# PSUM bank sharing between the routed and shared-expert paths in the expert phase: order of PE writes per step and the gate before the final add

A Trainium2 kernel in raw Bass, reviewed for correctness before it was run.

## The reference

~~~python
import numpy as np
import jax
import jax.numpy as jnp
def _softmax(x, axis=-1):
    return jax.nn.softmax(x, axis=axis)
def _gelu(x):
    return jax.nn.gelu(x, approximate=True)
def _silu(x):
    return jax.nn.silu(x)
def _sigmoid(x):
    return jax.nn.sigmoid(x)
def _layernorm(x, axis=-1, eps=1e-05):
    m = jnp.mean(x, axis=axis, keepdims=True)
    v = jnp.var(x, axis=axis, keepdims=True)
    return (x - m) / jnp.sqrt(v + eps)
def _scatter_add(tgt, idx, src, axis=0):
    return tgt.at[idx].add(src)
def _segment_sum(src, seg, n):
    return jax.ops.segment_sum(src, seg, n)
kernel_name = 'mk_seq_preln_d1_jaxref_r8_515cb0'
def setup_inputs(seed: int=0):
    np.random.seed(seed)
    _w = jnp.asarray
    def _L0_attn_setup():
        import jax, jax.numpy as jnp
        import numpy as np
        N_EMBD = 256
        N_QHEAD = 16
        N_KVHEAD = 4
        GROUP = N_QHEAD // N_KVHEAD
        HEAD_D = N_EMBD // N_QHEAD
        KV_DIM = N_EMBD // GROUP
        B, T = (2, 256)
        ROPE_BASE = 10000.0
        def _apply_rope(u):
            d = u.shape[-1]
            t = u.shape[2]
            i = jnp.arange(1, d // 2 + 1, dtype=jnp.float32)
            thetas = ROPE_BASE ** (-2.0 * (i - 1.0) / d)
            ang = jnp.arange(1, t + 1, dtype=jnp.float32)[:, None] * thetas
            cos = jnp.concatenate([jnp.cos(ang), jnp.cos(ang)], axis=1)
            sin = jnp.concatenate([jnp.sin(ang), jnp.sin(ang)], axis=1)
            left, right = (u[..., :d // 2], u[..., d // 2:])
            rot = jnp.concatenate([-right, left], axis=-1)
            return u * cos + rot * sin
        key = jax.random.key(seed)
        ks = jax.random.split(key, 9)
        s_in = 1.0 / np.sqrt(N_EMBD)
        return {'x': jax.random.normal(ks[0], (B, T, N_EMBD), dtype=jnp.float32), 'Wq': jax.random.uniform(ks[1], (N_EMBD, N_EMBD), jnp.float32, -s_in, s_in), 'bq': jax.random.uniform(ks[2], (N_EMBD,), jnp.float32, -s_in, s_in), 'Wk': jax.random.uniform(ks[3], (KV_DIM, N_EMBD), jnp.float32, -s_in, s_in), 'bk': jax.random.uniform(ks[4], (KV_DIM,), jnp.float32, -s_in, s_in), 'Wv': jax.random.uniform(ks[5], (KV_DIM, N_EMBD), jnp.float32, -s_in, s_in), 'bv': jax.random.uniform(ks[6], (KV_DIM,), jnp.float32, -s_in, s_in), 'Wo': jax.random.uniform(ks[7], (N_EMBD, N_EMBD), jnp.float32, -s_in, s_in), 'bo': jax.random.uniform(ks[8], (N_EMBD,), jnp.float32, -s_in, s_in)}
    _L0_attn_in = _L0_attn_setup()
    def _L0_ffn_setup():
        import jax, jax.numpy as jnp
        import numpy as np
        H = 256
        E = 64
        I = 64
        SI = 64
        TOP_K = 8
        B, T = (2, 64)
        key = jax.random.key(seed)
        ks = jax.random.split(key, 8)
        s = 0.02
        return {'h': jax.random.normal(ks[0], (B, T, H), jnp.float32), 'gate_w': jax.random.normal(ks[1], (E, H), jnp.float32) * s, 'gu_w': jax.random.normal(ks[2], (E, 2 * I, H), jnp.float32) * s, 'dp_w': jax.random.normal(ks[3], (E, H, I), jnp.float32) * s, 'sh_gate_w': jax.random.normal(ks[4], (SI, H), jnp.float32) * s, 'sh_up_w': jax.random.normal(ks[5], (SI, H), jnp.float32) * s, 'sh_down_w': jax.random.normal(ks[6], (H, SI), jnp.float32) * s, 'sh_gate1_w': jax.random.normal(ks[7], (1, H), jnp.float32) * s}
    _L0_ffn_in = _L0_ffn_setup()
    _d = {'L0_attn_x': _L0_attn_in['x'], 'L0_attn_Wq': _L0_attn_in['Wq'], 'L0_attn_bq': _L0_attn_in['bq'], 'L0_attn_Wk': _L0_attn_in['Wk'], 'L0_attn_bk': _L0_attn_in['bk'], 'L0_attn_Wv': _L0_attn_in['Wv'], 'L0_attn_bv': _L0_attn_in['bv'], 'L0_attn_Wo': _L0_attn_in['Wo'], 'L0_attn_bo': _L0_attn_in['bo'], 'L0_ffn_gate_w': _L0_ffn_in['gate_w'], 'L0_ffn_gu_w': _L0_ffn_in['gu_w'], 'L0_ffn_dp_w': _L0_ffn_in['dp_w'], 'L0_ffn_sh_gate_w': _L0_ffn_in['sh_gate_w'], 'L0_ffn_sh_up_w': _L0_ffn_in['sh_up_w'], 'L0_ffn_sh_down_w': _L0_ffn_in['sh_down_w'], 'L0_ffn_sh_gate1_w': _L0_ffn_in['sh_gate1_w']}
    _x0 = _d['L0_attn_x']
    _d['L0_attn_x'] = jax.random.normal(jax.random.fold_in(jax.random.key(seed), 1), (8, 512, 256), dtype=_x0.dtype)
    del _x0
    return _d
def reference(L0_attn_x, L0_attn_Wq, L0_attn_bq, L0_attn_Wk, L0_attn_bk, L0_attn_Wv, L0_attn_bv, L0_attn_Wo, L0_attn_bo, L0_ffn_gate_w, L0_ffn_gu_w, L0_ffn_dp_w, L0_ffn_sh_gate_w, L0_ffn_sh_up_w, L0_ffn_sh_down_w, L0_ffn_sh_gate1_w):
    def _L0_attn_ref(x, Wq, bq, Wk, bk, Wv, bv, Wo, bo):
        import jax, jax.numpy as jnp
        import numpy as np
        N_EMBD = 256
        N_QHEAD = 16
        N_KVHEAD = 4
        GROUP = N_QHEAD // N_KVHEAD
        HEAD_D = N_EMBD // N_QHEAD
        KV_DIM = N_EMBD // GROUP
        B, T = (2, 256)
        ROPE_BASE = 10000.0
        def _apply_rope(u):
            d = u.shape[-1]
            t = u.shape[2]
            i = jnp.arange(1, d // 2 + 1, dtype=jnp.float32)
            thetas = ROPE_BASE ** (-2.0 * (i - 1.0) / d)
            ang = jnp.arange(1, t + 1, dtype=jnp.float32)[:, None] * thetas
            cos = jnp.concatenate([jnp.cos(ang), jnp.cos(ang)], axis=1)
            sin = jnp.concatenate([jnp.sin(ang), jnp.sin(ang)], axis=1)
            left, right = (u[..., :d // 2], u[..., d // 2:])
            rot = jnp.concatenate([-right, left], axis=-1)
            return u * cos + rot * sin
        b, t, _ = x.shape
        q = x @ Wq.T + bq
        k = x @ Wk.T + bk
        v = x @ Wv.T + bv
        q = q.reshape(b, t, N_QHEAD, HEAD_D).transpose(0, 2, 1, 3)
        k = k.reshape(b, t, N_KVHEAD, HEAD_D).transpose(0, 2, 1, 3)
        v = v.reshape(b, t, N_KVHEAD, HEAD_D).transpose(0, 2, 1, 3)
        q = _apply_rope(q)
        k = _apply_rope(k)
        scale = jnp.sqrt(jnp.asarray(HEAD_D, q.dtype))
        q = q.reshape(b, N_KVHEAD, GROUP, t, HEAD_D)
        att = jnp.einsum('bhgqd,bhkd->bhgqk', q, k) / scale
        causal = jnp.tril(jnp.ones((t, t), dtype=bool))
        att = jnp.where(causal, att, jnp.asarray(-jnp.inf, att.dtype))
        att = jax.nn.softmax(att, axis=-1)
        y = jnp.einsum('bhgqk,bhkd->bhgqd', att, v)
        y = y.transpose(0, 3, 1, 2, 4).reshape(b, t, N_EMBD)
        return y @ Wo.T + bo
    def _L0_ffn_ref(h, gate_w, gu_w, dp_w, sh_gate_w, sh_up_w, sh_down_w, sh_gate1_w):
        import jax, jax.numpy as jnp
        import numpy as np
        H = 256
        E = 64
        I = 64
        SI = 64
        TOP_K = 8
        B, T = (2, 64)
        Bb, Tt, Hh = h.shape
        x = h.reshape(Bb * Tt, Hh)
        N = x.shape[0]
        logits = x @ gate_w.T
        topv, topi = jax.lax.top_k(logits, TOP_K)
        rw = jax.nn.softmax(topv.astype(jnp.float32), axis=-1).astype(x.dtype)
        W = jnp.zeros((N, E), x.dtype).at[jnp.arange(N)[:, None], topi].set(rw)
        gu = jnp.einsum('nh,eih->nei', x, gu_w)
        gate, up = (gu[..., :I], gu[..., I:])
        inter = jax.nn.silu(gate) * up
        inter_w = inter * W[:, :, None]
        out = jnp.einsum('nei,ehi->nh', inter_w, dp_w)
        sh_inter = jax.nn.silu(x @ sh_gate_w.T) * (x @ sh_up_w.T)
        sh_out = sh_inter @ sh_down_w.T
        sh_g = jax.nn.sigmoid(x @ sh_gate1_w.T)
        out = out + sh_g * sh_out
        return out.reshape(Bb, Tt, Hh)
    x = L0_attn_x
    x = x + _L0_attn_ref(_layernorm(x, axis=-1), L0_attn_Wq, L0_attn_bq, L0_attn_Wk, L0_attn_bk, L0_attn_Wv, L0_attn_bv, L0_attn_Wo, L0_attn_bo)
    x = x + _L0_ffn_ref(_layernorm(x, axis=-1), L0_ffn_gate_w, L0_ffn_gu_w, L0_ffn_dp_w, L0_ffn_sh_gate_w, L0_ffn_sh_up_w, L0_ffn_sh_down_w, L0_ffn_sh_gate1_w)
    return x
_drawn_inputs = setup_inputs
def setup_inputs(seed=0):
    import zlib
    import numpy as np
    out = dict(_drawn_inputs(seed))
    spreads = {}
    factors = {'L0_attn_Wq': 4.438,
     'L0_attn_bq': 8.0,
     'L0_attn_Wk': 4.388,
     'L0_attn_bk': 8.0,
     'L0_ffn_gate_w': 8.0,
     'L0_ffn_gu_w': 8.0,
     'L0_ffn_dp_w': 8.0,
     'L0_ffn_sh_gate_w': 8.0,
     'L0_ffn_sh_up_w': 8.0,
     'L0_ffn_sh_down_w': 8.0,
     'L0_ffn_sh_gate1_w': 8.0}
    for name, (base, spread) in spreads.items():
        noise = np.random.default_rng([zlib.crc32(name.encode()), seed]).standard_normal(out[name].shape)
        drawn = base * np.exp(spread * noise) if base else spread * noise
        out[name] = jnp.asarray(drawn.astype(out[name].dtype))
    for name, factor in factors.items():
        out[name] = (out[name] * factor).astype(out[name].dtype)
    return out
~~~

## The kernel before

This version failed with a data race:

~~~text
PsumBankConflict: PSUM bank conflict (core 0): PE WRITE(psC) and the earlier Activation READ(psC) both use PSUM bank 7, partitions 0-31, and nothing orders them: the earlier instruction is Activation instruction #1168 and engine PE is only synchronized with Activation instructions through #1162. Two engines may not access one 2048-byte PSUM bank within the same 32-partition quadrant at the same time, reads included and whether or not their bytes overlap (here partitions 0-127 on Activation and 0-63 on PE): the bank is one single-ported RAM per partition and the hardware does not arbitrate. On trn2 the NEFF runs to completion and NRT reports TRAINIUM_NC_ERROR_TYPE_PSUM_COLLISION (NRT_EXEC_COMPLETED_WITH_ERR, code 1004), a colliding read can return corrupted data and a colliding Activation or DVE write is mostly dropped; measured for every pairing of a PE write, an Activation read or write and a DVE read or write in one block, clean across quadrants and across banks. Order the two with a semaphore wait, or put them on different banks. (neuron-cc's scheduler fences such pairs, in a pass concourse does not run; Tile serializes the accesses to each PSUM bank.)
Prior Instruction I-14650 : ACT TensorCopy wait:S[down_psum]>=55 out=[dt.float32@innerT_set:[[768, 128], [1, 256]]] in=[dt.float32@psC_set+512:[[1024, 128], [1, 256]]]  update:S[innerT_ready]++1
[cut]
~~~

Parts that the change does not touch are left out, as marked.

~~~python
from contextlib import ExitStack
import numpy as np
import concourse.bass as bass
from concourse import mybir
F32 = mybir.dt.float32
F32R = mybir.dt.float32r
BF16 = mybir.dt.bfloat16
I32 = mybir.dt.int32
U32 = mybir.dt.uint32
ALU = mybir.AluOpType
ACT = mybir.ActivationFunctionType
AX = mybir.AxisListType
P = 128
BATCH, SEQ, D = 8, 512, 256
HEADS, KV_HEADS, HEAD_D = 16, 4, 16
KV_D = KV_HEADS * HEAD_D
QK_D = D + KV_D
QKV_D = D + 2 * KV_D
PAIRS_OF_HEADS = HEADS // 2
TILES = SEQ // P
TOKENS = BATCH * SEQ
ALL_TILES = TOKENS // P
KC = D // P
EXPERTS, INNER, TOP = 64, 64, 8
GU = 2 * INNER
SHARED = 2 * INNER + 1
ROUTED = TOKENS * TOP
BLOCKS = ROUTED // P + EXPERTS
ROW = D + 2 * TOP
C_IDX, C_DST = D, D + TOP
EPS = 1e-5
MASKED = -1e30
SKIP = 65536.0
C_IDENT, C_MASK1, C_MASK2, C_TRI, C_PIDX = 0, P, 2 * P, 3 * P, 4 * P
C_COS = 5 * P
C_SIN = C_COS + TILES * 8
C_NSIN = C_SIN + TILES * 8
C_BQKV = C_NSIN + TILES * 8
C_BO = C_BQKV + QKV_D
C_BLK = C_BO + D
C_DSTC = C_BLK + BLOCKS
C_DIGIT = C_DSTC + ALL_TILES * TOP
C_END = C_DIGIT + 4
def held(value):
    return max(value, 0) if isinstance(value, int) else value
def build(nc, x, const, wqkv, wo, wroute, wgu, wdp, wshd, out):
    rows_d = nc.dram_tensor("rows_d", (BLOCKS * P, ROW), F32, kind="Internal").ap()
    res_d = nc.dram_tensor("res_d", (ROUTED, D), F32, kind="Internal").ap()
    x2_d = nc.dram_tensor("x2_d", (TOKENS, D + SHARED), F32, kind="Internal").ap()
    x_v = x.rearrange("b (t p) h -> (b t) p h", p=P)
    x2_v = x2_d.rearrange("(t p) h -> t p h", p=P)
    with ExitStack() as top:
        sem = lambda n: top.enter_context(nc.semaphore(n))
        ksb = lambda n, s, d: top.enter_context(nc.sbuf_tensor(n, s, d))
# ... lines 55 to 60 left out
        with nc.sbuf_tensor("wdp_s", [P, EXPERTS * D], F32) as wdp_s:
# ... lines 62 to 66 left out
        with ExitStack() as ctx:
            sb = lambda n, s, d: ctx.enter_context(nc.sbuf_tensor(n, s, d))
            ps = lambda n, s: ctx.enter_context(nc.psum_tensor(n, s, F32))
# ... lines 70 to 157 left out
            BLANKS = 8
            PIECE = BLOCKS // BLANKS
            def blanks_for(b):
                blocks = (b + 1) * SEQ * TOP // P + EXPERTS - 1
                return min(BLANKS, -(-blocks // PIECE))
            UNIT = 5
            SLOTS = PAIRS_OF_HEADS * UNIT
            PRE_AT, PRE_EVERY, PRE_PARTS = 2, 9, 11
            POST_AT, POST_EVERY, POST_PARTS = 11, 7, 8
            SCATTER_AT = 12
            FIRST_EVERY = 5
            def banks(h, par, t):
                first = isinstance(h, int) and h * 2 + par == 0
                return (ps1 if first and t % 2 else psp), (2 if first and t else 1)
            def beat(steps, h, par, pre=True, main=True, behind=True, late=True):
                nxt = (h, 1) if par == 0 else (h + 1, 0)
                prv = (h, 0) if par == 1 else (h - 1, 1)
                for slot in range(SLOTS):
                    p, s = divmod(slot, UNIT)
                    ago = [((h, par, p - n) if main else None) if p >= n else
                           ((*prv, PAIRS_OF_HEADS + p - n) if behind else None) for n in (1, 2)]
                    if late and slot < SCATTER_AT:
                        steps["route"](h - 1, par, slot)
# ... lines 181 to 183 left out
                    for t in reversed(range(TILES)):
                        k = slot - PRE_AT - PRE_EVERY * t
                        if pre and -PRE_AT <= k < PRE_PARTS:
                            steps["pre"](*nxt, t, k)
                    steps["main"]((h, par, p) if main else None, *ago, s)
                    for t in reversed(range(TILES)):
                        k = slot - POST_AT - POST_EVERY * t
# ... lines 191 to 241 left out
            def _(pool):
# ... lines 243 to 291 left out
                def route(h, par, k):
                    b = h * 2 + par
                    c = lambda k, n=1: col[:, k:k + n]
                    def chained(ins, step):
                        ins.then_inc(s_pool, 1)
                        pool.wait_ge(s_pool, b * STEPS + step)
                        pool.sem_inc(waits_met)
                    STEPS = 12
# ... lines 300 to 338 left out
                def scatter(h, par, n):
                    b = h * 2 + par
                    if n == 0:
                        pool.wait_ge(s_sloti, b + 1)
                        pool.wait_ge(s_rw, b + 1)
                        pool.sem_inc(waits_met)
                        for piece in range(blanks_for(b) if isinstance(b, int) else BLANKS):
                            pool.wait_ge(s_blank[piece], 16)
                    t, k = divmod(n, TOP)
# ... lines 348 to 354 left out
            def _(pe):
# ... lines 356 to 358 left out
                def pre(h, par, t, k):
# ... lines 360 to 374 left out
                    if k in (9, 10):
                        if k == 9:
                            pe.wait_ge(s_lo, tile + 1)
                            src = qs[u][:]
                        else:
                            src = ks[:].rearrange("p g a c d -> p (g a) c d")
                        for half in range(2):
# ... lines 382 to 393 left out
                def pass1(h, par, p, s):
                    U = (h * 2 + par) * PAIRS_OF_HEADS + p
# ... lines 396 to 403 left out
                    elif s in (2, 3):
                        if s == 2:
                            pe.wait_ge(s_red, 5 * U + 2)
                        else:
                            pe.wait_ge(s_red, 5 * U + 1)
                            pe.wait_ge(s_m, held(U))
                        scores(h, par, p, 3 - s, 0, 2, s - 2)
                        scores(h, par, p, 3 - s, 384, 0, s - 2).then_inc(s_s1, 1)
                    else:
                        pe.wait_ge(s_red, 5 * U + 3)
                        scores(h, par, p, 1, 0, 1, 0)
                        scores(h, par, p, 1, 256, 1, 1).then_inc(s_s1, 1)
                def max_up(h, par, p, beside):
                    U = (h * 2 + par) * PAIRS_OF_HEADS + p
# ... lines 418 to 428 left out
                def pass2(h, par, p, s):
                    U = (h * 2 + par) * PAIRS_OF_HEADS + p
# ... lines 431 to 436 left out
                    elif s < 4:
                        scoresT(h, par, p, bank, 0, 1, s - 2)
                        scoresT(h, par, p, bank, 384, 3, s - 2).then_inc(s_s2, 1)
                    else:
                        scoresT(h, par, p, bank, 0, 2, 0)
                        scoresT(h, par, p, bank, 256, 2, 1).then_inc(s_s2, 1)
# ... lines 443 to 535 left out
            def _(act):
# ... lines 537 to 539 left out
                def pre(h, par, t, k):
# ... lines 541 to 559 left out
                    if k in (9, 10):
                        if t == 0 and k == 9:
                            act.wait_ge(s_s2, held(40 * (b - 1)))
                        rows = 96 if k == 9 else P
                        for half in range(2):
                            act.wait_ge(s_split_ps, 4 * tile + 2 * (k - 9) + half + 1)
                            act.copy((qT if k == 9 else kT)[par][0:rows, 4 * half:4 * half + 4, t * P:(t + 1) * P],
                                     psp[0:rows, half, :].bitcast(F32R).rearrange("p (n c) -> p n c", n=4)
                                     ).then_inc(s_split, 1)
# ... lines 569 to 573 left out
                def exps(h, par, p, s):
                    b = h * 2 + par
                    U = b * PAIRS_OF_HEADS + p
# ... lines 577 to 637 left out
            def _(dve):
# ... lines 639 to 687 left out
                def main(now, one, two, s):
# ... lines 689 to 701 left out
                    elif s < 4:
                        largest(2, 3 - s, 0, 384, [s - 2])
                        largest(0, 3 - s, 384, 128, [s - 2]).then_inc(s_red, 1)
                    else:
                        largest(1, 1, 0, 512, [0, 1]).then_inc(s_red, 1)
                        dve.wait_ge(s_red, 5 * U + 5)
# ... lines 708 to 765 left out
                        dve.wait_ge(s_base_ps, b + 1)
                        dve.tensor_tensor(col[:, 8:9], psq[0:EXPERTS, 0:1], col[:, 3:4], ALU.add).then_inc(s_tk, 1)
                        dve.wait_ge(s_tk, 4 * b + 1)
                        dve.tensor_tensor(col[:, 3:4], psq[0:EXPERTS, 1:2], col[:, 3:4], ALU.add).then_inc(s_base, 1)
                    if k == 8:
                        dve.wait_ge(s_pool, 12 * b + 8)
                        blk = cst[0:EXPERTS, C_BLK:C_BLK + BLOCKS]
                        dve.scalar_tensor_tensor(out=taken[:], in0=blk, scalar=col[:, 8:9], in1=taken[:],
                                                 op0=ALU.is_ge, op1=ALU.subtract).then_inc(s_tk, 1)
                        dve.wait_ge(s_tk, 4 * b + 2)
                        dve.scalar_tensor_tensor(out=taken[:], in0=blk, scalar=col[:, 9:10], in1=taken[:],
                                                 op0=ALU.is_ge, op1=ALU.subtract).then_inc(s_tk, 2)
                    if k == 9:
                        dve.wait_ge(s_thd, b + 1)
                        rank = psq[:, 0:TILES * EXPERTS].rearrange("p (t e) -> p t e", e=EXPERTS)
                        wide = lambda a: thd[:, a, :].unsqueeze(1).to_broadcast([P, TILES, EXPERTS])
                        dve.tensor_tensor(place[:], rank, wide(0), ALU.is_ge).then_inc(s_pl, 1)
                        dve.wait_ge(s_pl, 4 * b + 1)
                        dve.tensor_tensor(place[:], place[:], wide(1), ALU.mult).then_inc(s_pl, 1)
                        dve.wait_ge(s_pl, 4 * b + 2)
                        dve.tensor_tensor(place[:], rank, place[:], ALU.add).then_inc(s_pl, 1)
                        dve.wait_ge(s_pl, 4 * b + 3)
                        dve.tensor_tensor(place[:], place[:], chosen[:], ALU.mult).then_inc(s_pl, 1)
                    if k == 10:
                        dve.wait_ge(s_pl, 4 * b + 4)
                        dve.sem_inc(waits_met)
                        for t in range(TILES):
                            last = dve.max(slot_f[:, t, :], place[:, t, :])
                        last.then_inc(s_slot, 1)
                        if isinstance(b, int) and b == BATCH - 1:
                            dve.wait_ge(s_s2, BATCH * SLOTS)
                            dve.memset(wdp_s[INNER:P, :], 0.0).then_inc(e_wdp_zero, 1)
                program(dve, {"pre": pre, "main": main, "post": post, "route": route})
        with ExitStack() as ctx:
            sb = lambda n, s, d: ctx.enter_context(nc.sbuf_tensor(n, s, d))
            ps = lambda n, s: ctx.enter_context(nc.psum_tensor(n, s, F32))
            held_back = sb("held_back", [P, EXPERTS * D], F32)
            PAIRS = BLOCKS // 2
            G, R, Y, A = 16, 4, 10, 3
            GATE, TURN, DOWN = 2, 4, 6
            owner = sb("owner", [P, BLOCKS], F32)
            offs = sb("offs", [1, BLOCKS], I32)
            pidx_neg = sb("pidx_neg", [EXPERTS, P], F32)
            xg = sb("xg", [P, G, ROW], F32)
            xT = sb("xT", [P, A, 2, KC, P], F32)
            inner = sb("inner", [P, A, 2, P], F32)
            innerT = sb("innerT", [P, A, 2, P], F32)
            y = sb("y", [P, Y, D], F32)
            hit = sb("hit", [P, G // R, R, TOP], F32)
            picked = sb("picked", [P, G // R, R], F32)
            dst_i = sb("dst_i", [P, G], I32)
            yk = sb("yk", [P, 2, TOP, D], F32)
            xs = sb("xs", [P, 2, D + SHARED], F32)
            act_s = sb("act_s", [P, 2, INNER], F32)
            half_t = sb("half_t", [P, 2, 1], F32)
            sh = sb("sh", [P, 2, INNER], F32)
            shT = sb("shT", [INNER, 2, P], F32)
            acc = sb("acc", [P, 2, D], F32)
            fin = sb("fin", [P, 2, D], F32)
            psA = ps("psA", [P, 2, SEQ])
            psB = ps("psB", [P, 2, SEQ])
            psD = ps("psD", [P, 2, SEQ])
            psC = ps("psC", [P, 2, SEQ])
            (e_zero, e_neg, e_own_ps, e_own, e_offs, e_a_ps, e_a, e_b_ps, e_sg, e_in, e_c_ps, e_c, e_d_ps, e_d,
             e_hit, e_hits, e_pick, e_dst, c_half, c_gate, c_sh, c_t_ps, c_t, c_y_ps, c_mix) = [sem(n) for n in (
                 "zeros pidx_negated owner_psum owner_ready offsets_ready xgT_psum xgT_ready gu_psum silu_ready "
                 "inner_ready innerT_psum innerT_ready down_psum yrow_ready hit_ready hits_ready picked_ready "
                 "dst_ready shared_tanh shared_gate sh_ready shT_psum shT_ready shared_psum shared_added").split()]
            e_x = [sem(f"xg_in{k}") for k in range(G // 2)]
            e_out = [sem(f"y_out{k}") for k in range(Y)]
            c_in = [sem(f"yk_in{k}") for k in range(2)]
            c_out = [sem(f"fin_out{k}") for k in range(2)]
            c_acc = [sem(f"sum_step{k}") for k in range(2)]
            out_v = out.rearrange("b (t p) h -> (b t) p h", p=P)
            rows_v = rows_d.rearrange("(i b p) r -> i p b r", p=P, b=2)
            res_v = res_d.rearrange("(t p k) h -> t p (k h)", p=P, k=TOP)
            STEPS = PAIRS + DOWN + 1
            LOADED_BEFORE, SUMMED_AFTER = 26, 12
            SUM_STEPS, TURN_SHARED, DOWN_SHARED, MIX = 4, 2, 4, 5
            def complete(tile):
                return min(BLOCKS, (tile // TILES + 1) * SEQ * TOP // P + EXPERTS - 1)
            def every(tile):
                return 6 if tile // TILES == BATCH - 2 else 8
            def load_turn(tile):
                return complete(tile) + LOADED_BEFORE + every(tile) * (tile % TILES)
            def sum_step(tile):
                return (complete(tile) + every(tile) * (tile % TILES)) // 2 + SUMMED_AFTER
            late_sums = [tile for tile in range(ALL_TILES) if sum_step(tile) + MIX >= STEPS]
            def tile_at(step):
                return [(tile, step - sum_step(tile)) for tile in range(ALL_TILES)
                        if tile not in late_sums and 0 <= step - sum_step(tile) <= MIX]
            shared_bank = [(sum_step(tile) if tile not in late_sums else tile) % 2 for tile in range(ALL_TILES)]
            block = ctx.enter_context(nc.Block())
            @block.sync
            def _(sp):
                def load_tile(tile):
                    for n in range(Y):
                        written = (complete(tile) - n + Y - 1) // Y
                        sp.wait_ge(e_out[n], 16 * written)
                    if tile >= 2:
                        sp.wait_ge(c_acc[tile % 2], TOP * (tile // 2))
                        sp.wait_ge(c_sh, tile - 1)
                    sp.dma_start(yk[:, tile % 2].rearrange("p k h -> p (k h)"), res_v[tile]).then_inc(c_in[tile % 2], 16)
                    sp.dma_start(xs[:, tile % 2], x2_v[tile]).then_inc(c_in[tile % 2], 16)
                tile = 0
                for i in range(PAIRS):
                    j = 2 * i
                    if j >= G:
                        sp.wait_ge(e_a_ps, i - G // 2 + 1)
                        sp.wait_ge(e_pick, (j - G) // R + 1)
                    sp.dma_start(xg[:, j % G:j % G + 2, :], rows_v[i]).then_inc(e_x[i % (G // 2)], 16)
                    while tile < ALL_TILES and load_turn(tile) <= j + 1:
                        load_tile(tile)
                        tile += 1
                while tile < ALL_TILES:
                    load_tile(tile)
                    tile += 1
            @block.vector
            def _(dve):
                dve.tensor_scalar(pidx_neg[:], cst[0:EXPERTS, C_PIDX:C_PIDX + P], -1.0, None,
                                  ALU.mult).then_inc(e_neg, 1)
                dve.wait_ge(e_own_ps, 1)
                dve.tensor_copy(owner[:], psA[:, 0, 0:BLOCKS]).then_inc(e_own, 1)
                dve.wait_ge(e_own, 1)
                dve.tensor_scalar(offs[:], owner[0:1, :], float(D), None, ALU.mult).then_inc(e_offs, 1)
                def pick(q):
                    m, k = q % (G // R), q * R % G
                    for r in range(0, R, 2):
                        dve.wait_ge(e_x[(k + r) // 2], 16 * (q * R // G + 1))
                    own = owner[:, q * R:q * R + R].unsqueeze(2).to_broadcast([P, R, TOP])
                    dve.tensor_tensor(hit[:, m], xg[:, k:k + R, C_IDX:C_IDX + TOP], own,
                                      ALU.is_equal).then_inc(e_hit, 1)
                    dve.wait_ge(e_hit, q + 1)
                    dve.tensor_tensor(hit[:, m], xg[:, k:k + R, C_DST:C_DST + TOP], hit[:, m],
                                      ALU.mult).then_inc(e_hits, 1)
                    dve.wait_ge(e_hits, q + 1)
                    dve.tensor_reduce(picked[:, m], hit[:, m], AX.X, ALU.add).then_inc(e_pick, 1)
                def destine(q):
                    k = q * R % G
                    dve.wait_ge(e_pick, q + 1)
                    if q * R >= G:
                        for r in range(R):
                            j = q * R + r - G
                            dve.wait_ge(e_out[j % Y], 16 * (j // Y + 1))
                    dve.tensor_scalar(dst_i[:, k:k + R], picked[:, q % (G // R)], SKIP, None,
                                      ALU.add).then_inc(e_dst, 1)
                def gated(i):
                    dve.wait_ge(e_sg, i + 1)
                    a = i % A
                    up = psB[:, i % 2, 0:2 * GU].rearrange("p (b u i) -> p b u i", b=2, u=2)[:, :, 1, :]
                    dve.tensor_tensor(inner[:, a, :, 0:INNER], inner[:, a, :, 0:INNER], up, ALU.mult).then_inc(e_in, 1)
                def shared(tile):
                    u = tile % 2
                    dve.wait_ge(c_half, tile + 1)
                    dve.tensor_scalar(half_t[:, u], half_t[:, u], 0.5, 0.5, ALU.mult, ALU.add).then_inc(c_gate, 1)
                    dve.wait_ge(c_gate, tile + 1)
                    if tile >= 2:
                        dve.wait_ge(c_t_ps, tile - 1)
                    dve.scalar_tensor_tensor(out=sh[:, u], in0=act_s[:, u], scalar=half_t[:, u],
                                             in1=xs[:, u, D + INNER + 1:D + SHARED],
                                             op0=ALU.mult, op1=ALU.mult).then_inc(c_sh, 1)
                def add(tile, k):
                    u = tile % 2
                    if k == 0:
                        dve.wait_ge(c_in[u], 32 * (tile // 2 + 1))
                    else:
                        dve.wait_ge(c_acc[u], TOP * (tile // 2) + k)
                    at = tile * TOP + k
                    dve.scalar_tensor_tensor(out=acc[:, u], in0=yk[:, u, k], scalar=rw_all[:, at:at + 1],
                                             in1=xs[:, u, 0:D] if k == 0 else acc[:, u],
                                             op0=ALU.mult, op1=ALU.add).then_inc(c_acc[u], 1)
                def mix(tile):
                    u = tile % 2
                    dve.wait_ge(c_acc[u], TOP * (tile // 2 + 1))
                    dve.wait_ge(c_y_ps, tile + 1)
                    if tile >= 2:
                        dve.wait_ge(c_out[u], 16 * (tile // 2))
                    dve.tensor_tensor(fin[:, u], psC[:, shared_bank[tile], 2 * P:2 * P + D], acc[:, u],
                                      ALU.add).then_inc(c_mix, 1)
                pick(0)
                destine(0)
                for i in range(STEPS):
                    if 0 <= i - GATE < PAIRS:
                        gated(i - GATE)
                    if i % 2 == 1 and (i + 1) * 2 < BLOCKS:
                        pick((i + 1) // 2)
                        destine((i + 1) // 2)
                    for tile, s in tile_at(i):
                        if s == 0:
                            shared(tile)
                        if s < SUM_STEPS:
                            add(tile, 2 * s)
                            add(tile, 2 * s + 1)
                        if s == MIX:
                            mix(tile)
                for tile in late_sums:
                    shared(tile)
                    for k in range(TOP):
                        add(tile, k)
                    mix(tile)
            @block.scalar
            def _(act):
                act.wait_ge(e_zero, 1)
                def xT_copy(i):
                    act.wait_ge(e_a_ps, i + 1)
                    if i >= A:
                        act.wait_ge(e_b_ps, i - A + 1)
                    act.copy(xT[:, i % A], psA[:, i % 2, :].rearrange("p (b k n) -> p b k n", b=2, k=KC)).then_inc(e_a, 1)
                def silu(i):
                    act.wait_ge(e_b_ps, i + 1)
                    if i >= A:
                        act.wait_ge(e_c_ps, i - A + 1)
                    gate = psB[:, i % 2, 0:2 * GU].rearrange("p (b u i) -> p b u i", b=2, u=2)[:, :, 0, :]
                    act.activation(inner[:, i % A, :, 0:INNER], gate, ACT.Silu).then_inc(e_sg, 1)
                def innerT_copy(i):
                    act.wait_ge(e_c_ps, i + 1)
                    if i >= A:
                        act.wait_ge(e_d_ps, i - A + 1)
                    act.copy(innerT[:, i % A].rearrange("p b n -> p (b n)"), psC[:, i % 2, 0:2 * P]).then_inc(e_c, 1)
                def y_copy(i):
                    act.wait_ge(e_d_ps, i + 1)
                    for j in (2 * i, 2 * i + 1):
                        if j >= Y:
                            act.wait_ge(e_out[j % Y], 16 * (j // Y))
                    act.copy(y[:, 2 * i % Y:2 * i % Y + 2, :].rearrange("p b h -> p (b h)"), psD[:, i % 2, :]).then_inc(e_d, 1)
                def shared(tile):
                    u = tile % 2
                    act.wait_ge(c_in[u], 32 * (tile // 2 + 1))
                    if tile >= 2:
                        act.wait_ge(c_sh, tile - 1)
                    act.activation(act_s[:, u], xs[:, u, D:D + INNER], ACT.Silu)
                    act.activation(half_t[:, u], xs[:, u, D + INNER:D + INNER + 1], ACT.Tanh, scale=0.5).then_inc(c_half, 1)
                def shT_copy(tile):
                    u = tile % 2
                    act.wait_ge(c_t_ps, tile + 1)
                    if tile >= 2:
                        act.wait_ge(c_y_ps, tile - 1)
                    act.copy(shT[:, u], psC[0:INNER, shared_bank[tile], 2 * P:3 * P]).then_inc(c_t, 1)
                def store(tile):
                    act.wait_ge(c_mix, tile + 1)
                    act.dma_start(out_v[tile], fin[:, tile % 2, :]).then_inc(c_out[tile % 2], 16)
                stored = 0
                for i in range(STEPS):
                    if 0 <= i - DOWN < PAIRS:
                        y_copy(i - DOWN)
                    if 0 <= i - TURN < PAIRS:
                        innerT_copy(i - TURN)
                    for tile, s in tile_at(i):
                        if s == TURN_SHARED:
                            shT_copy(tile)
                    if 0 <= i - GATE < PAIRS:
                        silu(i - GATE)
                    if i < PAIRS:
                        xT_copy(i)
                    for tile, s in tile_at(i):
                        if s == 0:
                            shared(tile)
                    while stored not in late_sums and sum_step(stored) + MIX < i:
                        store(stored)
                        stored += 1
                for tile in late_sums:
                    shared(tile)
                    shT_copy(tile)
                    while stored < tile:
                        store(stored)
                        stored += 1
                while stored < ALL_TILES:
                    store(stored)
                    stored += 1
                for k in range(2):
                    act.wait_ge(c_out[k], 16 * ALL_TILES // 2)
            @block.tensor
            def _(pe):
                pe.wait_ge(e_neg, 1)
                pe.matmul(psA[:, 0, 0:BLOCKS], pidx_neg[:], taken[:], start=True, stop=True).then_inc(e_own_ps, 1)
                pe.wait_ge(e_offs, 1)
                pe.wait_ge(e_w, 16 * 2 * TILES)
                pe.wait_ge(e_wdp, 16 * TILES)
                pe.wait_ge(e_wdp_zero, 1)
                offsets = {}
                def load_offsets(j):
                    _, values = nc.values_load_multi_w_load_instructions(
                        offs[0:1, j:j + 4], engines=(mybir.EngineType.PE,), min_val=0, max_val=(EXPERTS - 1) * D,
                        skip_runtime_bounds_check_because="an owner counts the experts that end before a block, at most 63")
                    for r in range(4):
                        offsets[j + r] = values[r]
                def turn_x(i):
                    pe.wait_ge(e_x[i % (G // 2)], 16 * (2 * i // G + 1))
                    for b in range(2):
                        for c in range(KC):
                            last = pe.transpose(psA[:, i % 2, (b * KC + c) * P:(b * KC + c + 1) * P],
                                                xg[:, (2 * i + b) % G, c * P:(c + 1) * P], ident)
                    last.then_inc(e_a_ps, 1)
                def gate_up(i):
                    pe.wait_ge(e_a, i + 1)
                    for b in range(2):
                        off = offsets[2 * i + b]
                        for c in range(KC):
                            last = pe.matmul(psB[:, i % 2, b * GU:(b + 1) * GU], xT[:, i % A, b, c, :],
                                             wgu_s[:, bass.ds(off + c * GU, GU)], start=(c == 0), stop=(c == KC - 1))
                    last.then_inc(e_b_ps, 1)
                def turn_inner(i):
                    pe.wait_ge(e_in, i + 1)
                    for b in range(2):
                        last = pe.transpose(psC[:, i % 2, b * P:(b + 1) * P], inner[:, i % A, b, :], ident)
                    last.then_inc(e_c_ps, 1)
                def down(i):
                    if i >= 2:
                        pe.wait_ge(e_d, i - 1)
                    pe.wait_ge(e_c, i + 1)
                    for b in range(2):
                        off = offsets[2 * i + b]
                        last = pe.matmul(psD[:, i % 2, b * D:(b + 1) * D], innerT[:, i % A, b, :],
                                         wdp_s[:, bass.ds(off, D)], start=True, stop=True)
                    last.then_inc(e_d_ps, 1)
                def turn_shared(tile):
                    pe.wait_ge(c_sh, tile + 1)
                    pe.transpose(psC[0:INNER, shared_bank[tile], 2 * P:3 * P], sh[:, tile % 2, :], ident).then_inc(c_t_ps, 1)
                def down_shared(tile):
                    pe.wait_ge(c_t, tile + 1)
                    pe.matmul(psC[:, shared_bank[tile], 2 * P:2 * P + D], shT[:, tile % 2, :], shd_w[0:INNER, :],
                              start=True, stop=True).then_inc(c_y_ps, 1)
                for i in range(STEPS):
                    if i % 2 == 0 and i < PAIRS:
                        load_offsets(2 * i)
                    if 0 <= i - DOWN < PAIRS:
                        down(i - DOWN)
                    for tile, s in tile_at(i):
                        if s == DOWN_SHARED:
                            pe.wait_ge(c_t, tile + 1)
                    for tile, s in tile_at(i - 1):
                        if s == MIX:
                            pe.wait_ge(c_mix, tile + 1)
                    if 0 <= i - TURN < PAIRS:
                        turn_inner(i - TURN)
                    for tile, s in tile_at(i):
                        if s == TURN_SHARED:
                            turn_shared(tile)
                        if s == DOWN_SHARED:
                            down_shared(tile)
                    if 0 <= i - GATE < PAIRS:
                        gate_up(i - GATE)
                    if i < PAIRS:
                        turn_x(i)
                for tile in late_sums:
                    pe.wait_ge(c_mix, tile if tile == late_sums[0] else tile - 1)
                    turn_shared(tile)
                    down_shared(tile)
            @block.gpsimd
            def _(pool):
                pool.memset(inner[:], 0.0).then_inc(e_zero, 1)
                for j in range(BLOCKS):
                    if j % R == 0:
                        pool.wait_ge(e_dst, j // R + 1)
                    if j % 2 == 0:
                        pool.wait_ge(e_d, j // 2 + 1)
                    pool.indirect_dma_start(
                        res_d, bass.IndirectOffsetOnAxis(ap=dst_i[:, j % G:j % G + 1], axis=0), y[:, j % Y, :], None,
                        bounds_check=ROUTED - 1, oob_is_err=False).then_inc(e_out[j % Y], 16)
                for n in range(Y):
                    pool.wait_ge(e_out[n], 16 * ((BLOCKS - n + Y - 1) // Y))
def constants():
    c = np.zeros((P, C_END), np.float32)
    p = np.arange(P)
    c[:, C_IDENT:C_IDENT + P] = np.eye(P)
    c[:, C_MASK1:C_MASK1 + P] = np.where(p[None, :] > p[:, None], MASKED, 0.0)
    c[:, C_MASK2:C_MASK2 + P] = np.where(p[:, None] > p[None, :], MASKED, 0.0)
    c[:, C_TRI:C_TRI + P] = p[:, None] < p[None, :]
    c[:, C_PIDX:C_PIDX + P] = p[:, None]
    i = np.arange(1, HEAD_D // 2 + 1, dtype=np.float32)
    thetas = np.float32(10000.0) ** (np.float32(-2.0) * (i - np.float32(1.0)) / np.float32(HEAD_D))
    ang = np.arange(1, SEQ + 1, dtype=np.float32)[:, None] * thetas.astype(np.float32)
    for at, table in ((C_COS, np.cos(ang)), (C_SIN, np.sin(ang)), (C_NSIN, -np.sin(ang))):
        c[:, at:at + TILES * 8] = table.astype(np.float32).reshape(TILES, P, 8).transpose(1, 0, 2).reshape(P, -1)
    c[:, C_BLK:C_BLK + BLOCKS] = P * np.arange(BLOCKS)
    token = np.arange(ALL_TILES)[None, :, None] * P + p[:, None, None]
    c[:, C_DIGIT:C_END] = float(EXPERTS) ** np.arange(4)
    c[:, C_DSTC:C_DIGIT] = (token * TOP + np.arange(TOP) - SKIP).reshape(P, -1)
    return c
def kernel(**inputs):
    import concourse.bacc as _bacc
    from concourse.bass_utils import run_bass_kernel_spmd as _run
    a = {k.replace("L0_", ""): np.asarray(v) for k, v in inputs.items()}
    def rows(w):
        return np.ascontiguousarray(w.T.reshape(KC, P, -1).transpose(1, 0, 2))
    const = constants()
    const[:, C_BQKV:C_BQKV + QKV_D] = np.concatenate([a["attn_bq"], a["attn_bk"], a["attn_bv"]])[None, :]
    const[:, C_BO:C_BO + D] = a["attn_bo"][None, :]
    arrays = {
        "x_in": a["attn_x"],
        "const_in_d": const,
        "wqkv_in": rows(np.concatenate([a["attn_Wq"], a["attn_Wk"], a["attn_Wv"]])),
        "wo_in": rows(a["attn_Wo"]),
        "wroute_in": rows(np.concatenate([a["ffn_gate_w"], a["ffn_sh_gate_w"], a["ffn_sh_gate1_w"],
                                          a["ffn_sh_up_w"]])),
        "wgu_in": np.ascontiguousarray(
            a["ffn_gu_w"].reshape(EXPERTS, GU, KC, P).transpose(3, 0, 2, 1).reshape(P, -1)),
        "wdp_in": np.ascontiguousarray(a["ffn_dp_w"].transpose(2, 0, 1).reshape(INNER, -1)),
        "wshd_in": np.ascontiguousarray(a["ffn_sh_down_w"].T),
    }
    nc = _bacc.Bacc("TRN2", target_bir_lowering=False, num_devices=1)
    args = []
    for name, v in arrays.items():
        arrays[name] = np.ascontiguousarray(v)
        args.append(nc.dram_tensor(name, v.shape, mybir.dt.from_np(v.dtype), kind="ExternalInput").ap())
    args.append(nc.dram_tensor("out_d", (BATCH, SEQ, D), F32, kind="ExternalOutput").ap())
    build(nc, *args)
    r = _run(nc, [arrays], core_ids=[0])
    return r.results[0]["out_d"]
~~~

## The change

In the expert phase, the transposed routed activations and the shared-expert transpose and down projection use separate column halves of the two `psC` banks. The change issues the shared-expert PE work ahead of the step's routed transpose, so that the wait already made by `down` covers the earlier ACT read of that bank. It also makes the vector engine's final add wait until ACT has copied out the routed transpose of the same bank and step. Together these keep PE, ACT and DVE off one bank at the same time without spending another bank.

~~~diff
--- before.py
+++ after.py
@@ -937,8 +937,10 @@
                 def mix(tile):
                     u = tile % 2
                     dve.wait_ge(c_acc[u], TOP * (tile // 2 + 1))
                     dve.wait_ge(c_y_ps, tile + 1)
+                    step = STEPS if tile in late_sums else sum_step(tile) + DOWN_SHARED
+                    dve.wait_ge(e_c, min(PAIRS, step - TURN + 1))
                     if tile >= 2:
                         dve.wait_ge(c_out[u], 16 * (tile // 2))
                     dve.tensor_tensor(fin[:, u], psC[:, shared_bank[tile], 2 * P:2 * P + D], acc[:, u],
                                       ALU.add).then_inc(c_mix, 1)
@@ -1095,15 +1097,15 @@
                             pe.wait_ge(c_t, tile + 1)
                     for tile, s in tile_at(i - 1):
                         if s == MIX:
                             pe.wait_ge(c_mix, tile + 1)
-                    if 0 <= i - TURN < PAIRS:
-                        turn_inner(i - TURN)
                     for tile, s in tile_at(i):
                         if s == TURN_SHARED:
                             turn_shared(tile)
                         if s == DOWN_SHARED:
                             down_shared(tile)
+                    if 0 <= i - TURN < PAIRS:
+                        turn_inner(i - TURN)
                     if 0 <= i - GATE < PAIRS:
                         gate_up(i - GATE)
                     if i < PAIRS:
                         turn_x(i)
~~~

## The check

The check is the build for the chip, then a run in the instruction-level simulator with its race detector on. The run must end, and the outputs must be finite and agree with the reference within bounds. The ways it can end:

A. it passes
B. a data race: two accesses to the same memory (SBUF, PSUM or DRAM) that nothing orders, a PSUM bank conflict among them
C. a semaphore race: a wait that different increments can meet, or an increment or clear that is not ordered with a wait and can change what the wait sees
D. deadlock or hang: instructions wait on each other for ever, whether the build finds the cycle, the simulator stops, or the run times out
E. NaN or inf turns up in an output or on the way
F. wrong values: finite, but they differ from the reference by more than the check allows
G. a read of memory that was never written or still holds another tile's data, or an access out of bounds
H. the build refuses the kernel: no space, an operand or instruction that the hardware rules do not allow, or a check of the builder such as low-precision accumulation
I. the chip stops the program with an error

## The review, before the run

Sizes: `BLOCKS` = 320, `PAIRS` = 160, `STEPS` = 167. `sum_step` S is 59, 63, …, 155 (spacing 4), then 158 and 161. Tiles 27 to 31 are late. The bank is b = S % 2. `turn_inner(i - TURN)` at steps S+2 and S+4 uses the same bank, so every shared access meets routed traffic there.

**Step S+2, `turn_shared` into bank b.** The last ACT reader is `innerT_copy(S-4)`. `down(S-4)` runs earlier in the same PE step with `pe.wait_ge(e_c, i + 1)`, so that copy has ended. The old order put `turn_inner(S-2)` first, so ACT could read while PE wrote (S = 59, pair 57, bank 1, as reported). Now `turn_inner(S-2)` follows. On ACT, `innerT_copy(S-2)` waits `e_c_ps` before `shT_copy`, so both ACT reads follow both PE writes.

**Step S+4, `down_shared`.** `down(S-2)` has waited for `innerT_copy(S-2)`, and `c_t` covers `shT_copy`. `turn_inner(S)` follows in bank b, after `c_y_ps` may already have released the add.

**`mix` at S+5.** The new wait is `e_c >= S+1`, which means `innerT_copy(S)` is done and therefore `turn_inner(S)` too. DVE meets neither the PE write nor the ACT read. The next PE write to b is at S+6, behind `pe.wait_ge(c_mix, tile + 1)`, which still stands before both shared and routed writes. The next ACT read follows through `e_c_ps`.

**End of the loop.** Tile 25 (S = 158, bank 0) turns at 160, goes down at 162 and mixes at 163 with `e_c >= 159`, which is exactly pair 158. Tile 26 (S = 161, bank 1) turns at 163 beside pair 159, goes down at 165 after `down(159)` waited `e_c >= 160`, and mixes at 166. Its bound of 162 is capped to 160, which ACT reaches. No PE step 167 exists, but tile 27 waits `c_mix >= 27`. Later late tiles alternate banks and wait `c_mix >= tile - 1`, which covers the previous user of that bank.

**Deadlock.** `mix` at DVE step S+5 needs ACT step S+4. That needs PE step S+4 and `gated(S)` at DVE step S+2, both earlier. `turn_shared` at PE S+2 needs `c_sh` from DVE step S, which needs ACT's `shared` at ACT step S and the tile load. SP issues that load near its own i = S+1, eight pairs ahead of PE. Tiles 26 and 27 load in SP's tail and need adds from DVE steps 158 and 161, which do not depend on them. `c_out` for `mix(26)` needs `store(24)` at ACT step 161.

**Other buffers.**
- `psA`: `gate_up(i-2)` waits `e_a` before `turn_x(i)`.
- `psB`: `turn_inner(i-4)` still precedes `gate_up(i-2)` and waits `e_in`.
- `psD`: `e_d`.
- `sh`: `c_t_ps`. `shT`: `c_y_ps`. `fin`: `c_out`.
- `yk` and `xs`: `c_acc` and `c_sh`.
- `acc`: DVE only, and `mix(24)` is covered by the `c_acc` wait before `add(25, 6)`, ahead of `add(26, 0)`.

**Semaphores.** `e_c` is raised only by ACT, one per pair. A second waiter does no harm.

**PSUM bits.** The Trainium skill's PSUM page says a first matmul clears bits over the bank, not data. Every group in `psC` is a single write and nothing accumulates there, so `turn_inner` after `down_shared` leaves columns 256:512 intact.

**Numerics.** Values and column ranges are unchanged. Top-8 selection remains sensitive to attention error, in code outside the diff.

**Least trust:** the interval from `down_shared` through `turn_inner(S)` to `mix`, where three engines share one bank. Also, the earlier run stopped at step 61, so later shared work and the late tiles have not been seen to run in this arrangement.

Chances: A 0.85, B 0.05, C 0.01, D 0.03, E 0.01, F 0.03, G 0.01, H 0.01, I 0.00.

Forecast: A

## The result

The version passed the check. It also gave the right result on a Trainium2 chip.

## Why

The earlier run is the anchor. The ACT copy that the tool printed reads `psC_set+512`, which is bank 1, columns 0 to 255. Its wait on `down_psum` of 55 is `i - A + 1`, so it is `innerT_copy(57)`, at step 61. Tile 0 has `sum_step` 59, so its `turn_shared` falls at step 61 as well, in the same bank. In the old order PE issued `turn_inner(57)` and then wrote the bank again for the shared tile, while ACT could already be copying.

**Shared writes, steps S+2 and S+4 (S is the tile's `sum_step`).** The shared write now comes before the step's `turn_inner`. What lies behind it in that bank is the copy of pair i-6, and `down(i - DOWN)` in the same PE step has already passed `pe.wait_ge(e_c, i + 1)` for that pair. `down_shared` also waits on `c_t`, so `shT_copy` is over. The following `turn_inner` is on the same engine as the shared write.

**ACT at step S+2.** `innerT_copy` stands before `shT_copy` and waits for `e_c_ps`. Both ACT reads therefore come after both PE writes. With `shT_copy` placed first, of the step's two writes to the bank it would have waited only for the one behind `c_t_ps`, and `turn_inner` could have been writing during its read (not run).

**The add at S+5.** Moving `turn_inner(S)` behind `down_shared` means that `c_y_ps` no longer shows that PE has left the bank. The new wait, `dve.wait_ge(e_c, min(PAIRS, step - TURN + 1))`, asks for S+1 increments, so `innerT_copy(S)` and with it `turn_inner(S)` are finished.

By the code, this wait is a second guard for tiles 0 to 24. DVE runs `gated(S+3)` earlier in that step, and its `e_sg` comes from an ACT instruction issued after `innerT_copy(S)`. For tile 25, S is 158 and there is no pair 161, so nothing else on DVE covers the place: `turn_inner(158)` would be unordered with the add. The reorder alone, without the wait, was not run.

**The cap.** For tile 26 the bound would be 162, and for the late tiles 164, but `e_c` is raised only 160 times. Without `min(PAIRS, ...)` DVE would wait for ever (not run). For these tiles `down(159)` has already seen 160 copies before their down projection.

**The way back to PE.** At step S+6 the line `pe.wait_ge(c_mix, tile + 1)` still stands before both the shared write and `turn_inner(S+2)`, so the add has finished reading. Tile 27 waits for 27 adds, and the later ones for `tile - 1`, which covers the last user of their bank.

**No cycle.** In code order, the add at DVE step S+5 needs PE and ACT through step S+4. The `gated(S+3)` before it, which exists for tiles 0 to 24, needs both through step S+5. PE waits for that add only at step S+6, so each of these waits points to earlier work.

**Contents.** Shared and routed work keep separate column halves, and each write in `psC` is complete in itself. The Trainium skill's page "PSUM — Partial Sum Buffer" says that a first matmul clears status bits over its bank and leaves data in place. Nothing accumulates in `psC`, so a transpose issued after `down_shared` cannot spoil that result.

The evidence does not separate the two edits, since they were run together. The need for each one alone, and for the cap, rests on reading the code.

## On a chip

The Trainium skill's page "PSUM — Partial Sum Buffer" says that the chip neither arbitrates nor stalls on a bank conflict, so the ordering must come from waits, and the simulator's detector checked the orderings of its run. The page "ScalarE: Activation LUTs" says that activation results are not fp32-exact, and nothing shown says how closely the simulator models the `Silu` and `Tanh` tables. This version gave the right result on a Trainium2 chip, which settles the inputs that were run and no others.

## The review in hindsight

The forecast was right. The deciding step was the count at the add: "The new wait is `e_c >= S+1`, which means `innerT_copy(S)` is done and therefore `turn_inner(S)` too." It saw that `c_y_ps` "may already have released the add" once the order was swapped, which is the new exposure that the reorder makes. It also put numbers on the end of the loop, where the cap of 160 matters.

There is one real gap, in the deadlock paragraph. It says the add "needs ACT step S+4", which is right for the add's own waits, but for tiles 0 to 24 `gated(S+3)` comes first in the same DVE step and needs ACT and PE through step S+5. The conclusion stands because PE waits on `c_mix` only at step S+6, yet that paragraph does not state the margin of one step. The same omission hid that the new wait is decisive only for tile 25, since `e_sg` already covers tiles 0 to 24 and the `e_c` wait in `down(159)` covers tile 26 and the late tiles.

## What to carry to other kernels

When writes on one engine are reordered to cure a bank conflict, list again what every completion semaphore of that engine now proves: a signal that used to mean "the engine has left this bank" may now fire before a later write. Count PSUM hazards by bank and 32-partition quadrant and include reads against reads, since separate columns do not help. When a wait's bound is computed from a step number, check its largest value against the total of increments, and check the last trips, where the pipeline's other waits have run out.
